# A change to a kernel

A Trainium2 kernel in raw Bass. Each change is traced through the code before it is run; then its result is given, and at the end why.

## The inputs

From the reference program:

~~~python
kernel_name = 'mk_cond_seq_d4_seqx_r4_2608f1'
~~~

The reference program's inputs, by name, type and shape:

~~~text
x: float32 [32, 64, 256]
cond_1024: float32 [32, 256]
mask_BxS_bf0: bool [32, 64]
L0_cond_w_adaln1: float32 [512, 256]
L0_cond_b_adaln1: float32 [512]
L0_cond_w_adaln2: float32 [512, 256]
L0_cond_b_adaln2: float32 [512]
L0_cond_wq: float32 [256, 256]
L0_cond_bq: float32 [256]
L0_cond_wk: float32 [256, 256]
L0_cond_bk: float32 [256]
L0_cond_wv: float32 [256, 256]
L0_cond_bv: float32 [256]
L0_cond_wo: float32 [256, 256]
L0_cond_bo: float32 [256]
L0_cond_w1: float32 [1024, 256]
L0_cond_b1: float32 [1024]
L0_cond_w2: float32 [256, 1024]
L0_cond_b2: float32 [256]
L1_cond_norm1_w: float32 [256]
L1_cond_norm1_b: float32 [256]
L1_cond_norm2_w: float32 [256]
L1_cond_norm2_b: float32 [256]
L1_cond_adaln1_W: float32 [256, 768]
L1_cond_adaln1_b: float32 [768]
L1_cond_adaln2_W: float32 [256, 768]
L1_cond_adaln2_b: float32 [768]
L1_cond_in_proj_W: float32 [256, 1024]
L1_cond_conv_w: float32 [512, 1, 4]
L1_cond_conv_b: float32 [512]
L1_cond_x_proj_W: float32 [512, 80]
L1_cond_dt_proj_W: float32 [16, 512]
L1_cond_dt_proj_b: float32 [512]
L1_cond_A_log: float32 [512, 32]
L1_cond_Dp: float32 [512]
L1_cond_out_proj_W: float32 [512, 256]
L1_cond_w1: float32 [256, 384]
L1_cond_w2: float32 [256, 384]
L1_cond_w3: float32 [384, 256]
L2_cond_Wqkv: float32 [256, 768]
L2_cond_Wproj: float32 [256, 256]
L2_cond_bproj: float32 [256]
L2_cond_W1: float32 [256, 1024]
L2_cond_b1: float32 [1024]
L2_cond_W2: float32 [1024, 256]
L2_cond_b2: float32 [256]
L2_cond_g1: float32 [256]
L2_cond_be1: float32 [256]
L2_cond_g2: float32 [256]
L2_cond_be2: float32 [256]
L2_cond_Wada: float32 [256, 1536]
L2_cond_bada: float32 [1536]
L3_cond_adaln_mamba_w: float32 [256, 768]
L3_cond_adaln_mamba_b: float32 [768]
L3_cond_adaln_mlp_w: float32 [256, 768]
L3_cond_adaln_mlp_b: float32 [768]
L3_cond_mlp_w1: float32 [256, 512]
L3_cond_mlp_w2: float32 [256, 512]
L3_cond_mlp_w3: float32 [512, 256]
L3_cond_fwd_in_w: float32 [256, 1024]
L3_cond_fwd_xproj_w: float32 [512, 640]
L3_cond_fwd_dt_bias: float32 [512]
L3_cond_fwd_A_log: float32 [512, 64]
L3_cond_fwd_D: float32 [512]
L3_cond_fwd_out_w: float32 [512, 256]
L3_cond_bwd_in_w: float32 [256, 1024]
L3_cond_bwd_xproj_w: float32 [512, 640]
L3_cond_bwd_dt_bias: float32 [512]
L3_cond_bwd_A_log: float32 [512, 64]
L3_cond_bwd_D: float32 [512]
L3_cond_bwd_out_w: float32 [512, 256]
~~~

## The kernel

This version passes the check below. Parts that the changes do not touch are left out, as marked.

~~~python
import itertools
from contextlib import ExitStack
import numpy as np
import concourse.bass as bass
from concourse import mybir
P = 128
D = 256
KC = D // P
BATCH, SEQ = 32, 64
TOKENS = BATCH * SEQ
T = 512
NBLK = TOKENS // T
BB = T // SEQ
# ... lines 14 to 18 left out
DI = 512
DC = DI // P
# ... lines 21 to 38 left out
VCONV = _at
NVEC = _at + 16
# ... lines 41 to 54 left out
SCALE, SHIFT, GATE = range(3)
# ... lines 56 to 62 left out
HIDDEN1 = 3
# ... lines 64 to 73 left out
def pipe_jobs3(r):
    run, head = 0 <= r < RUNS, r < RUNS - 1
    jobs = []
# ... lines 77 to 97 left out
    if head:
        jobs += [(f"dt{j}", DC, 3) for j in range(DC)] + [("bc", DC, 3 if closes(r) else 9)]
    if closes(r):
        jobs += [("down0", DC, 5)]
    if head:
        jobs += [("bt", 1, 3)] + [(f"dtx{t}", 1, 3) for t in range(TT)]
    return jobs
def pipe_jobs1(r):
    head, tail = r < RUNS - 1, r >= 2 and r % 2 == 0
    first, gated = r % 2 == 1 and head, r >= 3 and r % 2 == 1 or r == RUNS
    norms = tail or r % 2 == 1 and r > 0
    jobs = []
# ... lines 110 to 128 stand in the diff
    if gated:
        jobs += [("down0", HIDDEN1, 3), ("down1", HIDDEN1, 8)]
    elif head and r % 2:
        jobs[-1] = ("dt3", 1, 12)
    if 0 <= r and r % 2 == 0 and head:
        jobs += [(f"z{j}", KC, 3) for j in range(DC)]
    if head:
        jobs += [("bt", 1, 3)] + [(f"dtx{t}", 1, 3) for t in range(TT)]
    return jobs
class Plan:
    def __init__(self, jobs, stride, start, end):
# ... lines 140 to 147 left out
    def read(self, name, later):
        return self.piece(name, self.at[name][1] - 1) + later
class Pipe:
    def __init__(self, states, together, jobs, stride, starts):
        self.states, self.together, self.jobs = states, together, jobs
# ... lines 153 to 160 left out
PIPES = {1: Pipe(32, 2, pipe_jobs1, 1, lambda r: 2 if r % 2 else 12 if r >= 2 else 28),
         3: Pipe(64, 1, pipe_jobs3, 2, lambda r: 2 if r >= 3 and r % 2 else 13 if r >= 1 else 3)}
SKIPS = (17, 19, 21, 23)
def pipe_steps1():
    pe, act, dve, pool = [], [], [], []
    for r in range(-1, RUNS + 1):
        head, tail = r < RUNS - 1, r >= 2 and r % 2 == 0
        first, gated = r % 2 == 1 and head, r >= 3 and r % 2 == 1 or r == RUNS
# ... lines 169 to 173 left out
        if tail:
            a += ["yt"]
            v += ["yt"] + [f"ytb{j}" for j in range(DC)] + ["out0", "x0", "out1", "x1"]
        if head and r % 2 == 0:
            a += ["silu_x"]
        if norms:
            a += ["square"]
            v += ["mean", "normed"]
            g += ["scaled", "h"]
        if head and r % 2 == 0:
            a += ["bc"]
# ... lines 185 to 199 stand in the diff
            g += ["product0", "product1"]
        if gated:
            v += ["down0", "end0", "down1", "end1"]
        if 0 <= r and r % 2 == 0 and head:
            a += ["silu_z"]
# ... lines 205 to 208 left out
        for to, names in ((act, a), (dve, v), (pool, g)):
            to += [f"{n}@{r}" for n in names]
# ... lines 211 to 214 left out
        run, head = 0 <= r < RUNS, r < RUNS - 1
# ... lines 216 to 251 left out
        for to, names in ((act, a), (dve, v), (pool, g)):
# ... lines 253 to 334 left out
def build(nc, a, out, c_rows):
# ... lines 336 to 339 left out
    with ctx:
# ... lines 341 to 345 left out
        MOD = sb("modulation", [P, len(SITES), 3, KC, BATCH])
        VEC = sb("vectors", [P, NVEC])
# ... lines 348 to 356 left out
        SCR = sb("scratch", [P, 2048])
# ... lines 358 to 360 left out
        WC = sb("weights_c", [P, 15360])
        WORK = sb("work", [P, 21504])
        PS = ctx.enter_context(nc.psum_tensor("psum", [P, 8, T], f32))
        def region(base, at, *dims):
            n = int(np.prod(dims))
            v = base[:, at:at + n]
            if len(dims) == 1:
                return v
            names = "abcd"[:len(dims)]
            return v.rearrange(f"p ({' '.join(names)}) -> p {' '.join(names)}",
                               **{k: s for k, s in zip(names[1:], dims[1:])})
# ... lines 372 to 381 left out
        XC_A = region(WORK, 18432, KC, T)
        SQ_A = region(WORK, 19456, KC, T)
        RSTD_A = region(WORK, 20480, T)
        LN_A = (XC_A, SQ_A, RSTD_A)
        NEXT_A = (region(WORK, 9216, KC, T), region(WORK, 10240, KC, T), region(WORK, 20992, T))
# ... lines 387 to 392 stand in the diff
        SG1 = lambda r: region(WORK, 19456, HIDDEN1, T) if r < RUNS else region(WC, 6720, HIDDEN1, T)
        GLU1 = lambda r: region(WORK, 9216, HIDDEN1, T) if r < RUNS else region(WC, 13824, HIDDEN1, T)
        XDBL = region(WC, 6208, T)
        A1 = region(WC, 15168, DC, 32)
        AHEAD = {
# ... lines 398 to 439 left out
        W1 = dict(inp=region(WC, 0, KC, 2 * DI), bc=region(WC, 2048, DC, 80), dt=region(WC, 2368, DI),
                  out=region(WC, 2880, DC, D))
        WM1 = dict(w1=region(WC, 3904, KC, 384), w2=region(WC, 4672, KC, 384), w3=region(WC, 5440, HIDDEN1, D))
# ... lines 443 to 453 left out
        def vec(name, c):
            return ZERO[:, 0:1] if name is None else VEC[:, VCOL[name] + c:VCOL[name] + c + 1]
# ... lines 456 to 489 left out
        def _(sp):
# ... lines 491 to 637 left out
        def _(pe):
            def pipeline(l):
                pl, st, ss, buf = PIPES[l], pipe[l], scan_sems[l], AHEAD[l]
                mine = st["pe"]
                pe.wait_ge(dma_w[l], 16 * NW[l])
                def made(engine, name):
                    pe.wait_ge(st[engine].semaphore, st[engine].lead(name))
# ... lines 645 to 649 left out
                def first(wait):
                    return lambda k: wait() if k == 0 else None
# ... lines 652 to 658 left out
                    def product(name, readers, weights, moving, ready=None, rows=P):
                        bank = next(banks)
                        for k in range(len(moving)):
                            yield plan.piece(name, k)
                            if k == 0:
                                claim(bank, *readers)
                            if ready:
                                ready(k)
                            last = nc.tensor.matmul(PS[0:rows, bank, :], weights[k], moving[k],
                                                    start=(k == 0), stop=(k == len(moving) - 1))
                        last.then_inc(mine.sem(f"{name}@{r}"), 1)
# ... lines 670 to 679 left out
                def chunk(w, j):
                    return [w[:, k, j * P:(j + 1) * P] for k in range(w.shape[1])]
                def tail(r, product, turn, by, yt, w, loaded=None):
# ... lines 683 to 685 left out
                    def gated(k):
# ... lines 687 to 695 left out
                def mean(r, product, by, nb, ready=None):
# ... lines 697 to 706 left out
                def beside1(r):
                    product, turn, by = jobs_of(r)
                    head, ends = r < RUNS - 1, r >= 2 and r % 2 == 0
                    norm1, gated = r % 2 == 1 and head, r >= 3 and r % 2 == 1 or r == RUNS
                    norms = ends or r % 2 == 1 and r > 0
                    nb = (r + 1) // 2 % NBLK if r % 2 else r // 2 - 1
                    xs = [XS1[:, k, :] for k in range(DC)]
                    h = [H[:, k, :] for k in range(KC)]
                    h2 = [H1B[:, k, :] for k in range(KC)]
# ... lines 716 to 721 stand in the diff
                        yield from mean(r, product, by, nb, first(lambda: made("dve", f"x1@{r}")) if ends else None)
# ... lines 723 to 739 stand in the diff
                    if gated and not norm1:
# ... lines 741 to 748 stand in the diff
                    if head:
                        for j in range(DC):
                            yield from product(f"dt{j}", [by("dve", f"dt{j}")], [W1["dt"][0:32, j * P:(j + 1) * P]],
                                               [XDBL[0:32, :]], first(lambda: made("act", f"bc@{r}")))
                    if gated:
                        for c in range(KC):
                            yield from product(f"down{c}", [by("dve", f"end{c}")], chunk(WM1["w3"], c),
                                               [GLU1(r)[:, k, :] for k in range(HIDDEN1)],
                                               lambda k: made("dve", f"up{k}@{r}"))
                    if 0 <= r and r % 2 == 0 and head:
                        for j in range(DC):
                            yield from product(f"z{j}", [by("dve", f"z{j}")], chunk(W1["inp"], DC + j), h)
# ... lines 761 to 764 left out
                def beside3(r):
# ... lines 766 to 787 left out
                    def gates(*chunks):
                        for j in chunks:
                            yield from product(f"z{j}", [by("dve", f"z{j}")], chunk(W3["z"], j), h,
                                               first(lambda: pe.wait_ge(dma_wz, 16 * r)) if r > 0 else None)
# ... lines 792 to 943 left out
            def attention(l, following, preceding=None):
                st = steps[l]
                mine = st["pe"]
                def made(engine, name):
                    pe.wait_ge(st[engine].semaphore, st[engine].lead(name))
# ... lines 949 to 970 left out
                for i in range(-1 if l == 0 else 0, NBLK + 1):
                    now, mlp, nxt = 0 <= i < NBLK, i >= 1, i < NBLK
                    def by(engine, name):
                        return st[engine].semaphore, st[engine].lead(f"{name}@{i}")
                    def ahead(second, last):
                        name = second if l == 0 else last
                        while i == NBLK and name and pipe[l + 1]["pe"].next < pipe[l + 1]["pe"].place[f"{name}@-1"]:
                            next(following)
# ... lines 979 to 981 left out
                    def product(name, bank, reads, weights, moving, ready=None):
                        claim(bank, reads)
                        for k in range(len(moving)):
                            if ready:
                                ready(k)
                            last = nc.tensor.matmul(PS[:, bank, :], weights[k], moving[k],
                                                    start=(k == 0), stop=(k == len(moving) - 1))
                        last.then_inc(mine.sem(f"{name}@{i}"), 1)
# ... lines 990 to 1168 left out
        def _(act):
# ... lines 1170 to 1175 left out
            f(CSILU[:, :, :], COND[:, :, :], ACT.Silu).then_inc(cond_silu_ready, 1)
            act.wait_ge(const_ready, 1)
            def pipeline(l):
                pl, st, ss, buf = PIPES[l], pipe[l], scan_sems[l], AHEAD[l]
                mine = st["act"]
                def made(engine, name):
                    act.wait_ge(st[engine].semaphore, st[engine].lead(name))
# ... lines 1183 to 1186 left out
                def copy_sums(r, yt, done):
                    yield 9
                    made("pe", f"dtx3@{r - 2}")
                    act.wait_ge(ss["sum_done"], r * pl.states)
# ... lines 1191 to 1197 left out
                def deviation(r, plan, rstd, done):
                    yield plan.read("var", 2)
                    made("pe", f"var@{r}")
                    f(rstd, rstd, ACT.Ln, bias=EPSC[:, 0:1]).then_inc(done("var"), 1)
                    made("act", f"var@{r}")
                    f(rstd, rstd, ACT.Exp, scale=-0.5).then_inc(done("rstd"), 1)
                def gate(r, tensor, at, last, name, done, copied="act"):
                    yield at
                    made(copied, f"{last}@{r}")
                    tables(SILU)
                    f(tensor, tensor, ACT.Silu).then_inc(done(name), 1)
                    tables(EXP_LN)
# ... lines 1210 to 1216 left out
                def scaled_inputs(r, plan, bank, done):
                    for t in (0, 1):
                        yield plan.read(f"dtx{t}", 2)
                        made("pe", f"dtx{t}@{r}")
                        f(buf["dtx"][(r + 1) % 2][:, t, :], bank[f"dtx{t}"], ACT.Copy).then_inc(done(f"dtx{t}"), 1)
                def beside1(r):
                    plan, bank, done = jobs_of(r)
                    head, ends = r < RUNS - 1, r >= 2 and r % 2 == 0
                    norm1, gated = r % 2 == 1 and head, r >= 3 and r % 2 == 1 or r == RUNS
# ... lines 1226 to 1240 stand in the diff
                        if r >= 0:
                            act.wait_ge(crow_out[1], 16 * (r + 1))
# ... lines 1243 to 1250 stand in the diff
                        yield from silu_x(25, XC1, added)
                    if norms:
                        yield from square(r, plan, done)
                    if head and r % 2 == 0:
# ... lines 1255 to 1271 stand in the diff
                    if 0 <= r and r % 2 == 0 and head:
                        yield from gate(r, Z1, plan.read("z3", 5), "z3", "silu_z", done, "dve")
                    if head:
                        yield plan.read("bt", 2)
                        made("pe", f"bt@{r}")
# ... lines 1277 to 1280 left out
                        f(buf["b"][(r + 1) % 2], bank["bt"][:, 0:TT * 80].rearrange(
                            "p (t n) -> p t n", t=TT)[:, :, 16:48], ACT.Copy).then_inc(done("bt"), 1)
                        yield from scaled_inputs(r, plan, bank, done)
                def beside3(r):
                    plan, bank, done = jobs_of(r)
                    run, head = 0 <= r < RUNS, r < RUNS - 1
                    def copy(name, dst):
                        yield plan.read(name, 2)
                        made("pe", f"{name}@{r}")
                        f(dst, bank[name], ACT.Copy).then_inc(done(name), 1)
# ... lines 1291 to 1302 left out
                    if closes(r):
                        made("act", f"gate3@{r}")
                        f(SG3, SG3, ACT.Silu).then_inc(done("silu_g"), 1)
                    if head:
                        made("dve", f"in3@{r}")
                        f(XS3, XS3, ACT.Silu).then_inc(done("silu_x"), 1)
                    if run:
                        made("dve", f"z3@{r}")
                        f(Z3, Z3, ACT.Silu).then_inc(done("silu_z"), 1)
                    tables(EXP_LN)
                    if head:
# ... lines 1314 to 1318 left out
                        f(BCROW, bank["bc"], ACT.Copy).then_inc(done("bc"), 1)
# ... lines 1320 to 1323 left out
                        f(buf["b"][(r + 1) % 2], bank["bt"][:, 0:TT * 64].rearrange("p (t n) -> p t n", t=TT),
                          ACT.Copy).then_inc(done("bt"), 1)
                        yield from scaled_inputs(r, plan, bank, done)
                beside = beside1 if l == 1 else beside3
                def finish():
                    def done(name):
                        return mine.sem(name)
                    def bank_pair(first):
                        return PS[:, first:first + 2, :].rearrange("p b (j n) -> p (b j) n", n=T // 2)
                    act.wait_ge(ss["sum_done"], RUNS * pl.states)
                    for i in range(2):
                        f(YT3[:, 2 * i, :], PS[:, 2 * i, :], ACT.Copy).then_inc(done(f"yt_{i}"), 1)
# ... lines 1336 to 1338 left out
                    for i in range(2):
                        made("pe", f"var_{i}")
                        f(RSTD_L[:, HALF[i]], PS[:, 4 + i, 0:T // 2], ACT.Ln, bias=EPSC[:, 0:1]).then_inc(done(f"var_{i}"), 1)
                        made("act", f"var_{i}")
                        f(RSTD_L[:, HALF[i]], RSTD_L[:, HALF[i]], ACT.Exp, scale=-0.5).then_inc(done(f"rstd_{i}"), 1)
                    tables(SILU)
                    for i in range(2):
                        made("pe", f"gate_{i}")
                        f(SG_L[:, :, HALF[i]], bank_pair((6, 0)[i]), ACT.Silu).then_inc(done(f"silu_g_{i}"), 1)
                def decay_of(q):
# ... lines 1349 to 1353 left out
                    if q >= DECAYS:
                        act.wait_ge(ss["state_ready"], q - DECAYS + 1)
# ... lines 1356 to 1358 left out
                    f(seqs[:, :, lo:lo + SEQ - 1], dts[:, :, lo:lo + SEQ - 1], ACT.Exp,
                      scale=rate).then_inc(ss["decay_ready"], 1)
                def scale_input(s, t):
                    r, n = divmod(s, pl.states)
                    if t == 0 and s >= INPUTS:
                        act.wait_ge(ss["input_ready"], (s - INPUTS + 1) * DC)
# ... lines 1365 to 1369 left out
                    weight = buf["b"][r % 2][:, t, n:n + 1]
# ... lines 1371 to 1374 left out
                    if t < scaled:
                        last = f(buf["scaled"][s % INPUTS][t], buf["dtx"][r % 2][:, t, :], ACT.Copy, scale=weight)
                        if t == scaled - 1 and loaded:
                            last.then_inc(ss["scaled_ready"], 1)
                    elif not loaded:
                        f(buf["diagonal"][:, s // 2 % 2, s % 2, :], IDENT[:, :], ACT.Copy,
                          scale=weight).then_inc(ss["scaled_ready"], 1)
# ... lines 1382 to 1402 left out
            def attention(l, following, preceding=None):
# ... lines 1404 to 1406 left out
                for i in range(-1 if l == 0 else 0, NBLK + 1):
                    now, mlp, nxt = 0 <= i < NBLK, i >= 1, i < NBLK
                    def made(engine, name):
                        act.wait_ge(st[engine].semaphore, st[engine].lead(f"{name}@{i}"))
                    def done(name):
                        return mine.sem(f"{name}@{i}")
                    def ahead(second, last):
                        name = second if l == 0 else last
                        while i == NBLK and name and pipe[l + 1]["act"].next < pipe[l + 1]["act"].place[f"{name}@-1"]:
                            next(following)
# ... lines 1417 to 1419 left out
                    def project(name, dst, bank):
                        for c in range(KC):
                            made("pe", f"{name}{c}")
                            f(dst[:, c, :], PS[:, bank + c, :], ACT.Identity,
                              bias=vec(cfg["b" + name], c)).then_inc(done(f"{name}{c}"), 1)
                    def square(name, centred, to):
                        made("dve", f"{name}_centred")
                        f(to, centred, ACT.Square).then_inc(done(f"{name}_square"), 1)
                    def rsqrt(name, bank, rstd):
                        made("pe", f"{name}_var")
                        f(rstd, PS[:, bank, :], ACT.Ln, bias=EPSC[:, 0:1]).then_inc(done(f"{name}_var"), 1)
                        made("act", f"{name}_var")
                        f(rstd, rstd, ACT.Exp, scale=-0.5).then_inc(done(f"{name}_rstd"), 1)
# ... lines 1433 to 1442 left out
                    def turned(p):
                        made("pe", f"tr{p}")
                        f(PT[:, p % 2, :, :], PS[:, 2:4, :].rearrange("p a (h n) -> p (a h) n", n=P),
                          ACT.Copy).then_inc(done(f"pt{p}"), 1)
                    def outputs(p):
                        made("pe", f"av{p}")
                        for c in range(KC):
                            last = f(AO[:, c, p * P:(p + 1) * P], PS[:, 4, c * P:(c + 1) * P],
                                     ACT.Identity, bias=vec(cfg["bv"], c))
                        last.then_inc(done(f"o{p}"), 1)
                    def gelus(*chunks):
                        tables(GELU)
                        for j in chunks:
                            made("pe", f"up{j}")
                            f(G[l][:, j, :], PS[:, (6, 7, 5)[j % 3], :], ACT.Gelu,
                              bias=vec(cfg["b1"], j)).then_inc(done(f"gelu{j}"), 1)
                        tables(EXP_LN)
                    behind("yt")
# ... lines 1461 to 1469 stand in the diff
                        square("next", NEXT_A[0], NEXT_A[1])
                    behind("rstd")
                    if mlp:
                        rsqrt("ln2", 7, LN_A[2])
                    if now:
# ... lines 1475 to 1518 left out
        def _(dve):
# ... lines 1520 to 1524 left out
            def pipeline(l):
                pl, st, ss, buf = PIPES[l], pipe[l], scan_sems[l], AHEAD[l]
                mine = st["dve"]
                def made(engine, name):
                    dve.wait_ge(st[engine].semaphore, st[engine].lead(name))
# ... lines 1530 to 1533 left out
                def by_sequence(ap):
                    return ap.rearrange("p (b s) -> p b s", s=SEQ)
                def zero_first(q):
                    col = SEQ - 1 if q // pl.steps % 2 else 0
                    v.memset(by_sequence(buf["decay"][q % DECAYS])[:, :, col:col + 1], 0.0).then_inc(ss["zeroed"], 1)
                def gated(r, plan, bank, done, name, total, c, b, site):
                    yield plan.read(name, 3)
                    made("pe", f"{name}@{r}")
                    gate = MOD[:, site, GATE, c, b * BB:(b + 1) * BB].unsqueeze(2).broadcast_to([P, BB, SEQ])
                    product, x = by_sequence(bank[name]), X[:, c, b * T:(b + 1) * T]
                    v.tensor_tensor(product, product, gate, ALU.mult).then_inc(done(name), 1)
# ... lines 1545 to 1547 left out
                def tail(r, plan, bank, done, yt, z, z_made, b, between=()):
                    yield 9
                    made("pe", f"dtx3@{r - 2}")
                    dve.wait_ge(ss["sum_done"], r * pl.states)
# ... lines 1552 to 1555 left out
                    for j in range(DC):
# ... lines 1557 to 1559 left out
                        v.tensor_tensor(YG[:, j, :], bank[f"ytb{j}"], z[:, j, :], ALU.mult).then_inc(done(f"ytb{j}"), 1)
                    for c in range(KC):
                        yield from gated(r, plan, bank, done, f"out{c}", f"x{c}", c, b, 2 * l)
                def centre(r, plan, bank, done, nb):
                    yield plan.read("mean", 3)
                    made("pe", f"mean@{r}")
                    v.tensor_tensor(XC, X[:, :, nb * T:(nb + 1) * T],
                                    bank["mean"].unsqueeze(1).broadcast_to([P, KC, T]),
                                    ALU.subtract).then_inc(done("mean"), 1)
                def normed(r, plan, bank, done):
# ... lines 1570 to 1572 left out
                    v.tensor_tensor(XC, XC, bank["var"].unsqueeze(1).broadcast_to([P, KC, T]),
                                    ALU.mult).then_inc(done("normed"), 1)
                def rectify(r, plan, bank, done, bias):
                    for j in range(DC):
                        yield plan.read(f"dt{j}", 3)
                        made("pe", f"dt{j}@{r}")
                        v.tensor_scalar(buf["dt"][(r + 1) % 2][:, j, :], bank[f"dt{j}"], vec(bias, j), None,
                                        ALU.add).then_inc(done(f"dt{j}"), 1)
                def scaled_inputs(r, plan, bank, done):
                    for t in (2, 3):
# ... lines 1583 to 1612 stand in the diff
                    norm1, mlp = r % 2 == 1 and head, r >= 3 and r % 2 == 1 or r == RUNS
                    norms = ends or r % 2 == 1 and r > 0
                    nb = (r + 1) // 2 % NBLK if r % 2 else r // 2 - 1
                    if ends:
                        yield from tail(r, plan, bank, done, YT1(r), Z1, f"silu_z@{r - 2}", nb)
                    if norms:
# ... lines 1619 to 1626 stand in the diff
                            made("pe", f"up{j}@{r}")
                            made("act", f"silu_g@{r}")
                            v.tensor_tensor(GLU1(r)[:, j, :], SG1(r)[:, j, :], bank[f"up{j}"],
                                            ALU.mult).then_inc(done(f"up{j}"), 1)
                    if head:
                        yield from rectify(r, plan, bank, done, "L1_cond_dt_proj_b")
                    if mlp:
                        for c in range(KC):
                            yield from gated(r, plan, bank, done, f"down{c}", f"end{c}", c, r // 2 - 1, 3)
# ... lines 1636 to 1644 left out
                def beside3(r):
# ... lines 1646 to 1659 left out
                    def gates(*chunks):
                        for j in chunks:
                            yield from copy(f"z{j}", Z3[:, j, :], f"ytb{j}@{r}" if r >= 1 else None)
# ... lines 1663 to 1679 left out
                    if closes(r):
                        for j in range(DC):
# ... lines 1682 to 1684 left out
                            v.tensor_tensor(GLU3[:, j, :], SG3[:, j, :], bank[f"up{j}"],
                                            ALU.mult).then_inc(done(f"up{j}"), 1)
# ... lines 1687 to 1693 left out
                def finish():
                    b = NBLK - 1
                    def done(name):
                        return mine.sem(name)
# ... lines 1698 to 1701 left out
                    def residual(name, total, i, bank, site):
                        made("pe", f"{name}_{i}")
                        seqs = slice(b * BB + i * BB // 2, b * BB + (i + 1) * BB // 2)
                        gate = MOD[:, site, GATE, :, seqs].unsqueeze(3).broadcast_to([P, KC, BB // 2, SEQ])
                        product = PS[:, bank, :].rearrange("p (c b s) -> p c b s", c=KC, s=SEQ)
                        v.tensor_tensor(product, product, gate, ALU.mult).then_inc(done(f"{name}_{i}"), 1)
                        made("dve", f"{name}_{i}")
                        x = X[:, :, b * T + i * T // 2:b * T + (i + 1) * T // 2]
                        v.tensor_tensor(x, x, halved(PS[:, bank, :]), ALU.add).then_inc(done(f"{total}_{i}"), 1)
                    dve.wait_ge(ss["sum_done"], RUNS * pl.states)
# ... lines 1712 to 1714 left out
                    for i in range(2):
                        made("pe", f"ytb_{i}")
                        v.tensor_tensor(YG[:, :, HALF[i]], bank_pair(4 + 2 * i), Z3[:, :, HALF[i]],
                                        ALU.mult).then_inc(done(f"ytb_{i}"), 1)
# ... lines 1719 to 1725 left out
                    for i in range(2):
                        made("act", f"rstd_{i}")
                        made("pool", f"scaled_{i}")
                        v.tensor_tensor(XC_L[:, :, HALF[i]], XC_L[:, :, HALF[i]],
                                        RSTD_L[:, HALF[i]].unsqueeze(1).broadcast_to([P, KC, T // 2]),
                                        ALU.mult).then_inc(done(f"normed_{i}"), 1)
                    for i in range(2):
                        made("pe", f"up_{i}")
                        made("act", f"silu_g_{i}")
                        v.tensor_tensor(GLU_L[:, :, HALF[i]], SG_L[:, :, HALF[i]], bank_pair(2 + 2 * i),
                                        ALU.mult).then_inc(done(f"up_{i}"), 1)
# ... lines 1737 to 1742 left out
                for q in range(pl.scans):
# ... lines 1744 to 1756 left out
                    if q > 0 and soon < pl.scans and soon % pl.steps < DECAYS:
                        dve.wait_ge(ss["state_ready"], q)
# ... lines 1759 to 1770 left out
            def attention(l, following, preceding=None):
# ... lines 1772 to 1807 left out
                for i in range(-1 if l == 0 else 0, NBLK + 1):
                    now, mlp, nxt = 0 <= i < NBLK, i >= 1, i < NBLK
                    upcoming = 2 * l if i + 1 < NBLK else 2 * l + 2
                    def made(engine, name, at=i):
                        dve.wait_ge(st[engine].semaphore, st[engine].lead(f"{name}@{at}"))
                    def done(name):
                        return mine.sem(f"{name}@{i}")
                    def ahead(second, last):
                        name = second if l == 0 else last
                        while i == NBLK and name and pipe[l + 1]["dve"].next < pipe[l + 1]["dve"].place[f"{name}@-1"]:
                            next(following)
# ... lines 1819 to 1821 left out
                    def residual(total, source, at, c, bank, bias, gate):
# ... lines 1823 to 1828 left out
                        by_sequence = MOD[:, gate, GATE, c, (i - 1) * BB:i * BB].unsqueeze(2).broadcast_to([P, BB, SEQ])
                        v.scalar_tensor_tensor(out=seqs(PS[:, bank, :]), in0=seqs(PS[:, bank, :]), scalar=bias,
                                               in1=by_sequence, op0=ALU.add,
                                               op1=ALU.mult).then_inc(done(f"{total}{c}_gated"), 1)
# ... lines 1833 to 1838 left out
                    def add_chunks(name, of, to):
                        v.tensor_tensor(to[:, 0, :], of[:, 0], of[:, 1], ALU.add).then_inc(done(name), 1)
                    def normed(name, h, rstd):
                        made("act", f"{name}_rstd")
                        made("dve", f"{name}_scaled")
                        v.tensor_tensor(h, h, rstd.unsqueeze(1).broadcast_to([P, KC, T]),
                                        ALU.mult).then_inc(done(f"{name}_normed"), 1)
# ... lines 1846 to 1849 left out
                    def seen(p):
# ... lines 1851 to 1853 left out
                        v.scalar_tensor_tensor(
                            out=s, in0=PS[:, 0:2, :].rearrange("p c (h m) -> p (c h) m", m=SEQ),
                            scalar=float(HD) ** -0.5, in1=add.unsqueeze(1).broadcast_to([P, HEADS, SEQ]),
                            op0=ALU.mult, op1=ALU.add).then_inc(done(f"seen{p}"), 1)
# ... lines 1858 to 1870 left out
                        if l == 0 and i == 0:
                            site_made(s, (7, 6, 5)[s % 3])
                    behind("mean")
                    if mlp:
                        for c, bank in enumerate((7, 3)):
# ... lines 1876 to 1882 stand in the diff
                        n = (i + 1) % NBLK
# ... lines 1884 to 1890 stand in the diff
                    if mlp:
                        if l == 0 and i == NBLK:
                            site_made(6, 4)
                        made("act", "ln2_square")
                        add_chunks("ln2_squares", LN_A[1], LN_A[1])
                        v.tensor_tensor(both(H2), both(LN_A[0]), wide(2 * l + 1, SCALE, i - 1),
                                        ALU.mult).then_inc(done("ln2_scaled"), 1)
# ... lines 1898 to 1919 left out
                    if nxt:
                        v.tensor_tensor(both(NEXT_A[0]), both(NEXT_A[0]), wide(upcoming, SCALE, (i + 1) % NBLK),
                                        ALU.mult).then_inc(done("next_scaled"), 1)
# ... lines 1923 to 1960 left out
        def _(pool):
# ... lines 1962 to 1969 left out
            def pipeline(l):
                pl, st, ss, buf = PIPES[l], pipe[l], scan_sems[l], AHEAD[l]
                mine = st["pool"]
                halves = (slice(0, 2), slice(2, 4))
                def made(engine, name):
                    pool.wait_ge(st[engine].semaphore, st[engine].lead(name))
# ... lines 1976 to 1979 left out
                def skip(r, done):
                    at = VCOL["L1_cond_Dp" if l == 1 else f"L3_cond_{DIRS[r % 2]}D"]
                    for i, two in enumerate(halves):
# ... lines 1983 to 1985 left out
                        g.tensor_tensor(buf["xs"][:, two, :], buf["xs"][:, two, :],
                                        VEC[:, at + 2 * i:at + 2 * i + 2].unsqueeze(2).broadcast_to([P, 2, T]),
                                        ALU.mult).then_inc(done(f"skip{i}"), 1)
                def add_halves(name, of, done):
                    g.tensor_tensor(SQ[:, 0, :], of[:, 0, :], of[:, 1, :], ALU.add).then_inc(done(name), 1)
                def norm(r, plan, done, site, to, nb, free, later=None):
# ... lines 1992 to 2000 left out
                    g.tensor_tensor(sequences(XC), sequences(XC), wide(site, SCALE, nb),
                                    ALU.mult).then_inc(done("scaled"), 1)
# ... lines 2003 to 2014 left out
                def beside1(r):
                    plan, head, ends = pl.plans[r], r < RUNS - 1, r >= 2 and r % 2 == 0
                    norm1 = r % 2 == 1 and 0 < r
                    nb = (r + 1) // 2 % NBLK if r % 2 else r // 2 - 1
                    def done(name):
                        return mine.sem(f"{name}@{r}")
# ... lines 2021 to 2033 left out
                    def done(name):
                        return mine.sem(f"{name}@{r}")
# ... lines 2036 to 2088 left out
                    def made(engine, name):
                        pool.wait_ge(st[engine].semaphore, st[engine].lead(f"{name}@{i}"))
# ... lines 2091 to 2163 left out
~~~

## The check

Each version is built for the chip and then run in the instruction-level simulator with its race detector on. The run must end, and the outputs must be finite and agree with the reference within bounds. A version can fail by a data race, a semaphore race, a deadlock, NaN or inf, wrong values, a read of memory that it has not written, or a refusal by the build. The simulator fills memory that was never written with NaN and refuses most reads of bytes that still belong to an earlier tile.

## Change 1, to the kernel above

~~~diff
--- before.py
+++ after.py
@@ -110,19 +110,22 @@
     if tail:
         jobs += [(f"ytb{j}", 1, 3) for j in range(DC)] + [(f"out{c}", DC, 3) for c in range(KC)]
     if norms:
-        jobs += [("mean", KC, 3 if gated or tail and head else 10)]
+        jobs += [("mean", KC, 3 if gated and not first or tail and head else 9)]
     if head and r % 2 == 0:
         jobs += [("bc", DC, 3)]
     if r == RUNS:
         jobs += [("var", KC, 10)]
-    if gated:
-        jobs += [(f"gate{j}", KC, 3) for j in range(HIDDEN1)]
+    gates = [(f"gate{j}", KC, 3) for j in range(HIDDEN1)]
+    if gated and not first:
+        jobs += gates
     if r < RUNS and norms:
-        jobs += [("var", KC, 3 if tail or gated and not first else 16)]
+        jobs += [("var", KC, 3 if tail or gated and not first else 12)]
     if gated and not first:
         jobs += [(f"up{j}", KC, 3) for j in range(HIDDEN1)]
     if first:
-        jobs += [(f"in{j}", KC, 7) for j in range(DC - 1)] + [("in3", KC, 14 if gated else 12), ("bc", DC, 3)]
+        jobs += [(f"in{j}", KC, 5) for j in range(DC - 1)] + [("in3", KC, 3 if gated else 14)]
+        jobs += gates[:-1] + [("gate2", KC, 9)] if gated else []
+        jobs += [("bc", DC, 3)]
         jobs += [(f"up{j}", KC, 3) for j in range(HIDDEN1)] if gated else []
     if head:
         jobs += [(f"dt{j}", 1, 4) for j in range(DC)]
@@ -185,15 +188,17 @@
         if r == RUNS:
             a += ["var", "rstd"]
         ups = [f"up{j}" for j in range(HIDDEN1)] if gated else []
-        if gated:
-            a += [f"gate{j}" for j in range(HIDDEN1)] + ([] if first else ["silu_g"])
+        gates = [f"gate{j}" for j in range(HIDDEN1)] if gated else []
+        if gated and not first:
+            a += gates + ["silu_g"]
         if not first:
             v += ups
         if r < RUNS and norms:
             a += ["var", "rstd"]
         if first:
-            v += [f"conv{j}_{i}" for j in range(DC) for i in (0, 1, 3, 2, 4, 5, 6, 7)] + ups
-            a += (["silu_g"] if gated else []) + ["silu_x", "bc"]
+            v += [f"conv{j}_{k}" for j in range(DC) for k in (1, 2, 3)]
+            v += [f"back{j}_{k}" for j in range(DC) for k in (1, 2, 3)] + ups
+            a += [f"tap{j}" for j in range(DC)] + gates + (["silu_g"] if gated else []) + ["silu_x", "bc"]
         if head:
             a += ["softplus"]
             v += [f"dt{j}" for j in range(DC)]
@@ -387,6 +392,7 @@
         TMP_A = region(SCR, 1024, T)
         KEYADD = region(SCR, 0, BATCH // 2, SEQ)
         H1B = region(WORK, 0, KC, T)
+        RAW1 = region(SCR, 0, DC, T)
         Z1, XS1, XC1 = (region(WORK, o, DC, T) for o in (1024, 3072, 5120))
         SOFT1 = region(WORK, 19456, DC, T)
         YT1 = lambda r: region(WORK, 19456, TT, DI) if r < RUNS else region(WC, 6720, TT, DI)
@@ -716,6 +722,10 @@
                     def low_rank():
                         yield from product("bc", [by("act", "bc")], [W1["bc"][:, k, :] for k in range(DC)], xs,
                                            first(lambda: made("act", f"silu_x@{r}")), 80)
+                    def gates(normed_in):
+                        for j in range(HIDDEN1):
+                            yield from product(f"gate{j}", [by("act", f"gate{j}")], chunk(WM1["w1"], j), h2,
+                                               first(lambda: made("pool", f"h@{normed_in}")))
                     if ends:
                         yield from tail(r, product, turn, by, YT1(r), W1["out"])
                     if norms:
@@ -723,17 +733,13 @@
                     if head and r % 2 == 0:
                         yield from low_rank()
                     if r < RUNS:
-                        if gated:
-                            for j in range(HIDDEN1):
-                                yield from product(f"gate{j}", [by("act", f"gate{j}")], chunk(WM1["w1"], j), h2,
-                                                   first(lambda: made("pool", f"h@{r - 1}")))
+                        if gated and not norm1:
+                            yield from gates(r - 1)
                         if norms:
                             yield from variance(r, product, by)
                     else:
                         yield from variance(r, product, by)
-                        for j in range(HIDDEN1):
-                            yield from product(f"gate{j}", [by("act", f"gate{j}")], chunk(WM1["w1"], j), h2,
-                                               first(lambda: made("pool", f"h@{r}")))
+                        yield from gates(r)
                     def up():
                         for j in range(HIDDEN1):
                             yield from product(f"up{j}", [by("dve", f"up{j}")], chunk(WM1["w2"], j), h2)
@@ -741,8 +747,10 @@
                         yield from up()
                     if norm1:
                         for j in range(DC):
-                            yield from product(f"in{j}", [by("dve", f"conv{j}_7")], chunk(W1["inp"], j), h,
+                            yield from product(f"in{j}", [by("act", f"tap{j}")], chunk(W1["inp"], j), h,
                                                first(lambda: h_made(r)))
+                        if gated:
+                            yield from gates(r - 1)
                         yield from low_rank()
                         if gated:
                             yield from up()
@@ -1226,15 +1234,29 @@
                     norms = ends or r % 2 == 1 and r > 0
                     def silu_x(at, source, ready):
                         yield at
-                        ready()
                         tables(SILU)
                         if gated and r < RUNS:
                             made("act", f"gate2@{r}")
                             f(SG1(r), SG1(r), ACT.Silu).then_inc(done("silu_g"), 1)
-                        for j in range(DC):
-                            last = f(XS1[:, j, :], source[:, j, :], ACT.Silu, bias=vec("L1_cond_conv_b", j))
-                        last.then_inc(done("silu_x"), 1)
+                        ready()
+                        f(XS1, source, ACT.Silu).then_inc(done("silu_x"), 1)
                         tables(EXP_LN)
+                    def taps(j):
+                        yield plan.read(f"in{j}", 2)
+                        made("pe", f"in{j}@{r}")
+                        if r >= 0 and j == 0:
+                            act.wait_ge(ss["skip_added"], r + 1)
+                        col = VCONV + j * 4 + 3
+                        f(RAW1[:, j, :], bank[f"in{j}"], ACT.Copy)
+                        for to in (XS1, XC1):
+                            last = f(to[:, j, :], bank[f"in{j}"], ACT.Identity, bias=vec("L1_cond_conv_b", j),
+                                     scale=VEC[:, col:col + 1])
+                        last.then_inc(done(f"tap{j}"), 1)
+                    def gates():
+                        for j in range(HIDDEN1):
+                            yield plan.read(f"gate{j}", 2)
+                            made("pe", f"gate{j}@{r}")
+                            f(SG1(r)[:, j, :], bank[f"gate{j}"], ACT.Copy).then_inc(done(f"gate{j}"), 1)
                     def low_rank():
                         yield plan.read("bc", 2)
                         made("pe", f"bc@{r}")
@@ -1243,8 +1265,9 @@
                         f(XDBL[0:80, :], bank["bc"][0:80, :], ACT.Copy).then_inc(done("bc"), 1)
                     def added():
                         act.wait_ge(ss["skip_added"], r + 1)
+                        made("dve", f"back3_3@{r - 1}")
                     def convolved():
-                        made("dve", f"conv3_7@{r}")
+                        made("dve", f"conv3_3@{r}")
                     if ends:
                         yield from copy_sums(r, YT1(r), done)
                     if head and r % 2 == 0:
@@ -1255,17 +1278,17 @@
                         yield from low_rank()
                     if r == RUNS:
                         yield from deviation(r, plan, bank["var"], done)
-                    if gated:
-                        for j in range(HIDDEN1):
-                            yield plan.read(f"gate{j}", 2)
-                            made("pe", f"gate{j}@{r}")
-                            f(SG1(r)[:, j, :], bank[f"gate{j}"], ACT.Copy).then_inc(done(f"gate{j}"), 1)
-                        if not norm1:
-                            yield from gate(r, SG1(r), plan.read("gate2", 4), "gate2", "silu_g", done)
+                    if gated and not norm1:
+                        yield from gates()
+                        yield from gate(r, SG1(r), plan.read("gate2", 4), "gate2", "silu_g", done)
                     if r < RUNS and norms:
                         yield from deviation(r, plan, bank["var"], done)
                     if norm1:
-                        yield from silu_x(plan.read("in3", 7), XS1, convolved)
+                        for j in range(DC):
+                            yield from taps(j)
+                        if gated:
+                            yield from gates()
+                        yield from silu_x(plan.read("gate2", 4) if gated else plan.read("in3", 8), XS1, convolved)
                         yield from low_rank()
                     if head:
                         yield from softplus(r, plan, done)
@@ -1461,9 +1484,10 @@
                     if now:
                         project("k", KF, 0)
                     behind("square")
+                    ahead("tap1", None)
                     if mlp:
                         square("ln2", LN_A[0], LN_A[1])
-                    ahead(None, "silu_x")
+                    ahead("tap3", "silu_x")
                     if now:
                         project("q", Q, 2)
                     if nxt:
@@ -1583,30 +1607,27 @@
                         yield plan.read(f"dtx{t}", 3)
                         made("pe", f"dtx{t}@{r}")
                         v.tensor_copy(buf["dtx"][(r + 1) % 2][:, t, :], bank[f"dtx{t}"]).then_inc(done(f"dtx{t}"), 1)
-                def convolve(r, plan, bank, done, j):
-                    x = by_sequence(bank[f"in{j}"])
-                    for shift in range(4):
-                        col = VCONV + j * 4 + 3 - shift
-                        weight = VEC[:, col:col + 1]
-                        yield plan.read(f"in{j}", 3 + shift)
-                        totals = (XS1[:, j, :], XC1[:, j, :])
-                        if shift == 0:
-                            made("pe", f"in{j}@{r}")
-                            if r >= 0:
-                                dve.wait_ge(ss["skip_added"], r + 1)
-                            v.tensor_scalar(totals[0], bank[f"in{j}"], weight, None,
-                                            ALU.mult).then_inc(done(f"conv{j}_0"), 1)
-                            v.tensor_scalar(by_sequence(totals[1])[:, :, SEQ - 1:SEQ], x[:, :, SEQ - 1:SEQ], weight, None,
-                                            ALU.mult).then_inc(done(f"conv{j}_1"), 1)
-                            continue
-                        for d in (1, 0) if shift == 1 else (0, 1):
-                            i = 2 * shift + d
-                            made("dve", f"conv{j}_{ {2: 3, 3: 0, 5: 3}.get(i, i - 2) }@{r}")
-                            to, plus = by_sequence(totals[d]), by_sequence(totals[0 if i == 3 else d])
-                            inside = slice(0, SEQ - shift) if d else slice(shift, SEQ)
-                            of = x[:, :, shift:SEQ] if d else x[:, :, 0:SEQ - shift]
-                            v.scalar_tensor_tensor(out=to[:, :, inside], in0=of, scalar=weight, in1=plus[:, :, inside],
-                                                   op0=ALU.mult, op1=ALU.add).then_inc(done(f"conv{j}_{i}"), 1)
+                def shifted(back, j, shift):
+                    col = VCONV + j * 4 + 3 - shift
+                    inside = slice(0, SEQ - shift) if back else slice(shift, SEQ)
+                    x, to = by_sequence(RAW1[:, j, :]), by_sequence((XC1 if back else XS1)[:, j, :])[:, :, inside]
+                    of = x[:, :, shift:SEQ] if back else x[:, :, 0:SEQ - shift]
+                    return v.scalar_tensor_tensor(out=to, in0=of, scalar=VEC[:, col:col + 1], in1=to,
+                                                  op0=ALU.mult, op1=ALU.add)
+                def convolve(r, plan, done):
+                    for j in range(DC):
+                        for shift in (1, 2, 3):
+                            yield plan.read(f"in{j}", 3 + shift)
+                            made("act", f"tap{j}@{r}")
+                            if shift > 1:
+                                made("dve", f"conv{j}_{shift - 1}@{r}")
+                            shifted(False, j, shift).then_inc(done(f"conv{j}_{shift}"), 1)
+                    for j in range(DC):
+                        for shift in (1, 2, 3):
+                            yield plan.read("in3", 6 + 3 * j + shift)
+                            if shift > 1:
+                                made("dve", f"back{j}_{shift - 1}@{r}")
+                            shifted(True, j, shift).then_inc(done(f"back{j}_{shift}"), 1)
                 def beside1(r):
                     plan, bank, done = jobs_of(r)
                     head, ends = r < RUNS - 1, r >= 2 and r % 2 == 0
@@ -1619,8 +1640,7 @@
                         yield from centre(r, plan, bank, done, nb)
                         yield from normed(r, plan, bank, done)
                     if norm1:
-                        for j in range(DC):
-                            yield from convolve(r, plan, bank, done, j)
+                        yield from convolve(r, plan, done)
                     if mlp:
                         for j in range(HIDDEN1):
                             yield plan.read(f"up{j}", 3)
@@ -1876,7 +1896,7 @@
                             residual("x", "proj", i - 1, c, bank, vec(cfg["bo"], c), site(0))
                         made("dve", "x1")
                         add_chunks("ln2_added", X[:, :, (i - 1) * T:i * T], LN_A[1])
-                        ahead("conv0_7", "in1")
+                        ahead("conv1_1", "in1")
                     if nxt:
                         if l == 0 and i + 1 < NBLK:
                             dve.wait_ge(dma_x[i + 1], 16)
@@ -1884,7 +1904,7 @@
                         add_chunks("next_added", X[:, :, n * T:(n + 1) * T], NEXT_A[1])
                     if mlp:
                         centre("ln2", LN_A[0], 5, i - 1)
-                        ahead("conv1_3", "in3")
+                        ahead("conv2_1", "in3")
                     if nxt:
                         centre("next", NEXT_A[0], 4, (i + 1) % NBLK)
                     behind("normed")
~~~

### Trace

1. Hunks in order.
 - `pipe_jobs1`: spacings change. For `first` rounds the gate jobs move to after `in3`.
 - `pipe_steps1`: ACT gains `tap0..3`, with the gates after them. DVE gets `conv{j}_1..3` for all j, then `back{j}_1..3`.
 - Buffers: `RAW1 = region(SCR, 0, DC, T)`, 4x512 = 2048 columns.
 - PE `beside1`: a helper `gates`. The readers of `in{j}` banks become `("act", "tap{j}")`.
 - ACT `beside1`: `taps`, `gates`, one whole-tile `silu_x`, and `added` and `convolved` wait on new names.
 - ACT attention: `ahead("tap1", None)` and `ahead("tap3", "silu_x")`.
 - DVE: `convolve` is rebuilt on `shifted`; `ahead` names become `conv1_1` and `conv2_1`.

2. Does PE order match the job list? For r=3 (odd, head, gated) jobs run mean, var, in0..in3, gate0..gate2, bc, up0..up2, dt, down. PE yields mean, `variance`, `in{j}`, `gates(r - 1)`, `low_rank()`, `up()`, dt, down: equal. For r=1 the gates vanish from both. For an odd round without head, `gated and not first` gives mean, gates, var, up, and PE does the same through `if gated and not norm1`. At r=RUNS the list has var, gates, up, and PE runs variance, then `gates(r)`. No mismatch.

3. Do semaphore names match issue order? ACT at r=3: var, rstd, tap0..3, gate0..2, silu_g, silu_x, bc. Code: `deviation`, four `taps`, `gates()`, then `silu_x` with silu_g ahead of the tile, then `low_rank`. Equal. DVE: conv0_1, conv0_2, conv0_3, conv1_1 and so on to conv3_3, then back0_1 to back3_3, then ups, then dt. `convolve` issues exactly that, followed by the up loop and `rectify`.

4. Arithmetic. The old code formed the sum of w[3-shift]*x over shifts, then Silu with the conv bias. Now `taps` writes w3*x+bias into both XS1 and XC1, since an ACTIVATE computes func(scale*in+bias). `shifted` adds shifts 1..3 with `col = VCONV + j * 4 + 3 - shift`. Forward, shift 1: columns 1..63 receive x[0..62]. Backward: columns 0..62 receive x[1..63]. Edges keep only the terms that exist, as before. Silu then has no bias, which is correct because the bias is already inside, for XC1 as well as XS1.

5. Operand legality. The taps read one PSUM bank of 512 fp32 on ACT and write SBUF; `scale=VEC[:, col:col + 1]` is a [P,1] operand. DVE `scalar_tensor_tensor` now reads both tensors from SBUF on the same partitions, so the two-quadrant hazard is absent. `f(XS1, source, ...)` covers 2048 elements per partition, all SBUF. RAW1 ends at column 2048 of a 2048-column tensor, exactly inside.

6. Read-after-write on XS1, round 1. Each `taps(j)` issues three ACT instructions and increments on the last; the Trainium skill describes the ScalarE queue as strict FIFO, so tap{j} covers RAW1, XS1 and XC1. DVE waits `made("act", f"tap{j}@{r}")` before shift 1 and on `conv{j}_{shift-1}` before the next in-place add. The back adds have no tap wait of their own; does back0_1 lack ordering? DVE already waited for tap0 through tap3 in the first loop, so XC1 and RAW1 are covered. back2 and back3 wait for their predecessor. ACT Silu at odd r waits conv3_3, which follows all forward adds in the DVE stream.

7. Even rounds: ACT reads XC1 after `made("dve", f"back3_3@{r - 1}")`. This wait is new; the old silu of round r-1 waited for everything through conv3_7. XS1 overwrite still waits `skip_added`.

8. Overwrite at the next odd round. tap0 at r=3 writes RAW1, XS1 and XC1. It waits `skip_added >= 4`, the wait removed from DVE and now on ACT. For RAW1 and XC1, round 1's last DVE access is back3_3@1, and ACT already waited for that at silu_x of round 2. XC1's reader at round 2 was ACT itself, in silu_x@2; PE's bc@2 waited for that silu_x, and ACT waited for bc@2 in `low_rank`. Taps 1..3 follow tap0 on the queue. At r=-1 no earlier round exists.

9. PSUM banks. The only reader of an `in{j}` bank is now ACT, and PE's claim names `by("act", f"tap{j}")`, the last of the three reads. No DVE read of that bank remains, because shifts read RAW1. Gate banks still name `("act", "gate{j}")`.

10. SG1 and H1B. Gates write SG1 (WORK 19456..20992) later than before, and ups read it after silu_g. SOFT1 shares the columns, and in the printed step order softplus still comes after the ups. silu_g precedes `ready()`, so silu_g never waits on the convolution. H1B is still read last by the ups.

11. Can a wait cycle form in an odd round? PE: in, gates, bc, up. ACT: taps need in and, for r >= 0, tap0 also needs `skip_added`; gates need gate; silu_x needs conv3_3, which needs taps. DVE: ups wait up and silu_g; backs wait nothing on PE after in3. bc waits silu_x, and up follows bc. All edges point forward. At r=3 the spacing sum through the ups, counting pieces plus gaps, falls, so growth past a round's end is not indicated.

12. Attention l=0 at i=NBLK. ACT issues up to tap1 before the ln2 square; DVE goes up to conv1_1 before `centre("ln2")`. ACT's tap needs PE's in1, and H comes from the norm of block 0 made at i=NBLK-1. DVE's conv1_1 needs tap1, which ACT issues without an ln2 wait. tap3 then precedes the ln2 rsqrt, after the ln2 square is already issued. The PE `ahead` positions are left out, so the printed side shows no cycle but does not complete the proof.

13. RAW1 aliases KEYADD (SCR 0..1023) and TMP_A (SCR 1024..1535). tap0 and tap1 overwrite the first, tap2 the second. KEYADD appears to belong to masked scores under `now`, false at i=NBLK; the lines that fill it, whether again for l=2, and the readers of TMP_A are left out. That stays the main open risk, without a printed line that shows a fault.

14. Weighing. No certain fault appears. The riskiest new access is ACT's writes into RAW1/XC1 across rounds, closed by `made("dve", f"back3_3@{r - 1}")` with the `skip_added` wait in `taps`. What remains is the SCR overlap with attention: stale mask values or a race would be the likely form. The forecast is a pass.

Verdict before the run: it passes the check (chance of passing: 70 in 100).

### Result

The version passed the check. It also gave the right result on a Trainium2 chip.

## Why change 1 passed

A near version deadlocked:

~~~text
DeadlockException: Deadlock detected!
simulate(): machine quiescent with 20 timeline(s) still parked — deadlock:
  core 0 I-2873: parked on SemWait { wait: SyncWait { sync_type: semaphore, id: 129, ant_name: Some("dve_steps0"), wait_mode: sem_ge_imm, wait_value: Some(145), wait_reg: None }, receive_overhead_ns: 12 }
  core 0 I-36394: parked on SemWait { wait: SyncWait { sync_type: semaphore, id: 129, ant_name: Some("dve_steps0"), wait_mode: sem_ge_imm, wait_value: Some(144), wait_reg: None }, receive_overhead_ns: 8 }
[cut]
~~~

From that version to this one:

~~~diff
--- before.py
+++ after.py
@@ -1485,7 +1485,8 @@
                         project("k", KF, 0)
                     behind("square")
+                    ahead("tap1", None)
                     if mlp:
                         square("ln2", LN_A[0], LN_A[1])
-                    ahead(None, "silu_x")
+                    ahead("tap3", "silu_x")
                     if now:
                         project("q", Q, 2)
@@ -1896,5 +1897,5 @@
                         made("dve", "x1")
                         add_chunks("ln2_added", X[:, :, (i - 1) * T:i * T], LN_A[1])
-                        ahead("conv0_3", "in1")
+                        ahead("conv1_1", "in1")
                     if nxt:
                         if l == 0 and i + 1 < NBLK:
@@ -1904,5 +1905,5 @@
                     if mlp:
                         centre("ln2", LN_A[0], 5, i - 1)
-                        ahead("conv1_3", "in3")
+                        ahead("conv2_1", "in3")
                     if nxt:
                         centre("next", NEXT_A[0], 4, (i + 1) % NBLK)
~~~

The tightest place is the end of attention layer 0 (`i == NBLK`), where `ahead` pulls round -1 of the next pipeline into the streams of PE, ACT and DVE (Pool's lines are left out). With `l == 0` it takes its first argument.

The change moves the first convolution tap to ACT, so DVE's conv0_1 now waits `made("act", f"tap{j}@{r}")`. In the near version DVE ran `ahead("conv0_3", "in1")` before `centre("ln2", ...)`, while ACT had only `ahead(None, "silu_x")`, which is nothing for layer 0. ACT's `square("ln2", ...)` waits `made("dve", f"{name}_centred")`. Thus DVE waits for tap0, queued on ACT behind the square, and the square waits for a centring queued on DVE behind conv0_1.

The message fits: two waits on `dve_steps0`, values 144 and 145. Likely these are the waiters for ln2_centred and ln2_squares; the engines are not named.

Here `ahead("tap1", None)` stands before the square, so tap0 is issued without waiting for the centring. `ahead("tap3", "silu_x")` issues further taps before the ln2 rsqrt, for DVE's `ahead("conv2_1", "in3")`. The rule is from the code: on an in-order stream, work pulled ahead must have its producer pulled ahead of any wait that depends on it. Which hunk alone suffices was not run.

The trace in hindsight. Step 12 takes `ahead("tap1", None)` to issue tap1 itself, and that is right: its loop runs while `next` is below that place, and stops once tap1 has been issued. Step 12 decided it: ACT issues taps "before the ln2 square", and the near version's deadlock is that position missing. It did not spell out the cycle the line prevents, and the last step named the RAW1/XC1 writes as riskiest instead.

Step 12 rested on left-out PE lines. Step 13's SCR overlap rested on left-out KEYADD and TMP_A lines; the run and the chip result settle that doubt for this version, without showing the lines. Step 11's falling sum recounts as 103 to 94 for r=3, mean through the ups.

To carry over. When a change moves a producer to another engine in code that is interleaved with an earlier phase, check each run-ahead point on the consumer's engine against the producer's position in its own stream. Look for a wait between them that depends on the consumer's later work.
